# A change to a kernel

A Trainium2 kernel in raw Bass. Each change is traced through the code before it is run; then its result is given, and at the end why.

## The inputs

From the reference program:

~~~python
kernel_name = 'mk_perceiver_d1_seqx_r8_099cb9'
~~~

The reference program's inputs, by name, type and shape:

~~~text
x: float32 [8, 32, 512]
ctx_4096: float32 [8, 512, 512]
L0_xattn_Wq: float32 [1536, 512]
L0_xattn_Wk: float32 [384, 512]
L0_xattn_Wv: float32 [384, 512]
L0_xattn_Wo: float32 [512, 1536]
L0_attn_wq_a: float32 [192, 512]
L0_attn_q_norm_w: float32 [192]
L0_attn_wq_b: float32 [6144, 192]
L0_attn_wkv_a: float32 [128, 512]
L0_attn_kv_norm_w: float32 [64]
L0_attn_wkv_b: float32 [8192, 64]
L0_attn_wo: float32 [512, 4096]
L0_ffn_weight: float16 [512, 512]
L0_ffn_bias: float16 [1, 512]
~~~

## The kernel

This version passes the check below. Parts that the changes do not touch are left out, as marked.

~~~python
from contextlib import ExitStack
import numpy as np
import concourse.bass as bass
from concourse import mybir
ALU = mybir.AluOpType
ACT = mybir.ActivationFunctionType
AX = mybir.AxisListType
F32 = mybir.dt.float32
F32R = mybir.dt.float32r
F16 = mybir.dt.float16
P = 128
B, S, D = 8, 32, 512
TOK = B * S
TT = TOK // P
KC = D // P
CTX = 512
H, KV, HD = 16, 4, 96
G = H // KV
KVD = KV * HD
KEYS = CTX + S
HALF = KEYS // 2
NK = KVD // P
NV = CTX // P
NU = NK + NV
OT = H * HD // P
OG = OT // KV
XSCALE = 1.0 / float(np.sqrt(np.float32(HD)))
NH, NOPE, ROPE, VD = 32, 128, 64, 128
QL, KL = 192, 64
QB = QL - P
LAT = QL + KL + ROPE
MSCALE = 1.0 / float(np.sqrt(np.float32(NOPE + ROPE)))
LN_EPS, RMS_EPS = 1e-5, 1e-6
PAIRS = (B - 4) // 2
WARM = 5
B_PROJ, B_S, B_LAT, B_PAIR = 0, 2, 4, 6
B_TURN, B_OUT = 6, 7
NPAIR = NH // 2
RC = NH // 2 * ROPE
NQUAD = NH // 4
HP = NPAIR // 2
PARTNER = [i ^ 16 for i in range(32)]
def is_first(b):
    return isinstance(b, int) and b == 0
def left(b):
    return B - 1 - b if isinstance(b, int) else B
def each_batch(engine, step):
    step(0, 0)
    with engine.Fori(0, PAIRS) as i:
        for u in (1, 2):
            step(2 * i + u, u % 2)
    for b in range(2 * PAIRS + 1, B):
        step(b, b % 2)
def blocks_of(j):
    out, r = [], 0
    while r < P:
        head, at = divmod(P * j + r, HD)
        n = min(HD - at, P - r)
        out.append((r, head, at, n))
        r += n
    return out
def bits(halves):
    return halves.bitcast(F32)
def build(nc, A, out):
    with ExitStack() as ctx:
        def sb(name, shape, dt=F32, scope=ctx):
            return scope.enter_context(nc.sbuf_tensor(name, shape, dt))
        def sem(name):
            return ctx.enter_context(nc.semaphore(name))
        def overlay(region, nbytes, *groups):
            made = []
            for group in groups:
                with ExitStack() as scope:
                    made.append([sb(n, s, d, scope) for n, s, d in group])
            sb(region, [P, nbytes // 4])
            return made
        ps = ctx.enter_context(nc.psum_tensor("ps", [P, 8, 512], F32))
        xs = sb("xs", [P, TT, D])
# ... lines 79 to 87 left out
        bias = sb("bias", [P, D], F16)
# ... lines 89 to 95 left out
        (wq,), (kt1, v1, qc1, vlst, pt4), (wah, wal, was, mraw1, mraw2), (wo3, wf16, wf), (wc3,) = overlay(
            "r_wq", 32768,
            [("wq", [P, KC, H * HD], F32)],
            [("kt1", [HD, 2, KV, KEYS], F32R), ("v1", [P, NV + 1, KVD], F32), ("qc1", [HD, 2, H, S], F32R),
             ("vlst", [P, TT, KVD], F32), ("pt4", [P, P], F32)],
            [("wah", [P, NH, KL], F32R), ("wal", [P, NH, KL], F32R), ("was", [P, NH, KL], F32R),
# ... lines 102 to 104 left out
        (raw,), (woxr1,), (woxl1,), (qlah, qlal, qlbh, qlbl), (x3h, x3l) = overlay(
            "r_raw", 8192,
            [("raw", [P, KC, CTX], F32)], [("woxr1", [P, 4, D], F32)], [("woxl1", [P, 4, D], F32R)],
            [("qlah", [P, TOK], F32R), ("qlal", [P, TOK], F32R), ("qlbh", [P, TOK], F32R), ("qlbl", [P, TOK], F32R)],
            [("x3h", [P, KC, TOK], F32R), ("x3l", [P, KC, TOK], F32R)])
# ... lines 110 to 159 left out
        rope_scratch = nc.dram_tensor("rope_scratch", [2, 3, P, RC], F32, kind="Internal").ap()
        vlat = nc.dram_tensor("vlat_scratch", [TOK, KVD], F32, kind="Internal").ap()
        QPARTS = H * HD // 512
# ... lines 163 to 175 left out
        s_xn = sem("s_xn")
        s_xn_turned, s_xnT, s_xnT_low = sem("s_xn_turned"), sem("s_xnT"), sem("s_xnT_low")
# ... lines 178 to 183 left out
        s_k_high = sem("s_k_high")
        s_k_out, s_v_out = sem("s_k_out"), sem("s_v_out")
        s_keys = sem("s_keys")
        s_latent_keys = [sem(f"s_latent_keys{par}") for par in range(2)]
        s_latent_values = [sem(f"s_latent_values{par}") for par in range(2)]
        s_q_high, s_q_low = sem("s_q_high"), sem("s_q_low")
        s_scores, s_negmax, s_exps, s_probs, s_turned, s_probsT, s_probsT_lat, s_attended, s_attended_lat, s_placed = (
            sem(n) for n in ("s_scores", "s_negmax", "s_exps", "s_probs", "s_turned", "s_probsT", "s_probsT_lat",
                             "s_attended", "s_attended_lat", "s_placed"))
        s_wox_high, s_wox_low = sem("s_wox_high"), sem("s_wox_low")
        s_half_high, s_half_split, s_out_split = (
            sem(n) for n in ("s_half_high", "s_half_split", "s_out_split"))
        s_product = sem("s_product")
        s_residual = sem("s_residual")
        s_absorb_raw, s_absorb_out = sem("s_absorb_raw"), sem("s_absorb_out")
        s_absorbed, s_absorbed_high, s_absorbed_low = (
            sem(n) for n in ("s_absorbed", "s_absorbed_high", "s_absorbed_low"))
        s_rope_high, s_rope_low, s_rope_saved = sem("s_rope_high"), sem("s_rope_low"), sem("s_rope_saved")
        s_latents, s_squares, s_normed = sem("s_latents"), sem("s_squares"), sem("s_normed")
        s_latT, s_latT_high, s_latT_low = sem("s_latT"), sem("s_latT_high"), sem("s_latT_low")
        s_keyT, s_keyT_out, s_key_partner = sem("s_keyT"), sem("s_keyT_out"), sem("s_key_partner")
        s_queries, s_query_lat, s_rope_read = (
            sem(n) for n in ("s_queries", "s_query_lat", "s_rope_read"))
        s_mla_scores, s_mla_masked, s_mla_max, s_mla_shifted, s_mla_exps, s_mla_inverse, s_mla_probs, s_mla_probsT = (
            sem(n) for n in ("s_mla_scores", "s_mla_masked", "s_mla_max", "s_mla_shifted", "s_mla_exps",
                             "s_mla_inverse", "s_mla_probs", "s_mla_probsT"))
        s_weighted, s_weighted_high, s_weighted_low = (
            sem(n) for n in ("s_weighted", "s_weighted_high", "s_weighted_low"))
        s_combined, s_combined_high, s_combined_low = (
            sem(n) for n in ("s_combined", "s_combined_high", "s_combined_low"))
        s_wf_exact = sem("s_wf_exact")
        s_out = sem("s_out")
        mv = small[:, 0:4].rearrange("p (t c) -> p t c", t=TT)
        bns = small[:, 4:16].rearrange("p (t c) -> p t c", t=TT)
        va, sd, rr, nt = (small[:, 16 + 4 * i:20 + 4 * i] for i in range(4))
# ... lines 219 to 224 left out
        NPRO = NK + H * HD // P + TT
        QTILES = H * HD // P
        def cbank(p):
            if p < 6 or p == 8:
                return B_PAIR + p % 2
            return B_LAT + (p + (p > 8)) % 2
        def pbank(t):
            return B_PAIR + 1 - t
        def xbank(q):
            return 2 * (q % 2)
        def ybank(q):
            return 2 * (q % 2) + 1
        def of_batch(x, h, j):
            return x[:, HP * h:HP * h + HP, :].rearrange("p a (t j s) -> p j t a s", t=TT, j=4)[:, j]
        def kbank(b, par, j):
            return B_PROJ + (j if is_first(b) else (par + j) % 2)
        def sbank(g):
            return B_S + 2 * (g % 2)
        def latents_turned(g):
            return ps[:, sbank(g) + 1, HALF:HALF + P]
        def probs(g, first, last):
            return pr[:, S * g + first:S * g + last]
        def last_turned(i):
            return ps[:, (B_PROJ + 1, B_LAT)[i], 0:TOK].rearrange("p (k c) -> p k c", k=2)
        OPIECES = 1 + OG
        def vbank(b, par, i):
            return B_S + 1 if is_first(b) and i == 0 else B_PROJ + (par + NK + i) % 2
        KDMA, LKDMA = 16 * 6, 16 * 2
        @block.sync
        def _(sp):
            for k in range(KC):
                sp.dma_start(wst[:, 0, k, :], A["wkT"][:, k, :]).then_inc(s_wk[k], 16)
            sp.dma_start(wst[:, 1], A["wvT"]).then_inc(s_wv, 16)
            sp.dma_start(xs[:], A["x"].rearrange("(t p) d -> p t d", p=P)).then_inc(s_x, 16)
            for i in range(QPARTS):
                c = slice(512 * i, 512 * i + 512)
                sp.dma_start(wq[:, :, c], A["wqT"][:, :, c]).then_inc(s_wq[i], 16)
            def context(b):
                sp.wait_ge(s_ctx_low, KC * b)
                for k in range(KC):
                    sp.dma_start(raw[:, k, :], A["ctxT"][b][:, k, :]).then_inc(s_ctx[k], 16)
            def keys(b, par):
                for j in range(NK):
                    sp.wait_ge(s_k_out, NK * b + j + 1)
                    for r, g, at, n in blocks_of(j):
                        sp.dma_start(bits(kt[par][at:at + n, :, g, S:KEYS]),
                                     bits(kst[r:r + n, :, j, :])).then_inc(s_keys, 16)
            def latent_keys(b, par):
                for half in range(2):
                    sp.dma_start(bits(kt[par][:, half, :, 0:S]),
                                 bits(klat[:, half, :, bass.ds(S * b, S)])).then_inc(s_latent_keys[par], 16)
            def latent_values(b, par):
                for g in range(KV):
                    c = slice(HD * g, HD * g + HD)
                    sp.dma_start(vv[par][S * g:S * g + S, NV, c], vlat[bass.ds(S * b, S), c]
                                 ).then_inc(s_latent_values[par], 16)
# ... lines 281 to 301 left out
            def out_weights(n):
                sp.dma_start(woxr[n][:], A["woxT"][:, 4 * n:4 * n + 4, :]).then_inc(s_wox[n], 16)
            def rope_load(c):
                sp.dma_start(rope_raw[c][:], A["wqr"][c]).then_inc(s_rope_raw[c], 16)
            def rope_save(c):
                sp.wait_ge(s_rope_low, c + 1)
                sp.dma_start(rope_scratch[0, c], bits(rope_hi[c])).then_inc(s_rope_saved, 16)
                sp.dma_start(rope_scratch[1, c], bits(rope_lo[c][:])).then_inc(s_rope_saved, 16)
# ... lines 310 to 349 left out
            sp.wait_ge(s_rope_saved, 96)
            first, second = slice(0, NH // 2), slice(NH // 2, NH)
            for i, whole in enumerate((wrh, wrl)):
                for c, r in enumerate((first, second)):
                    sp.dma_start(bits(whole[:, r, :].rearrange("p h c -> p (h c)")), rope_scratch[i, c]
                                 ).then_inc(s_wr, 16)
            for i in range(2):
                for j, r in enumerate((first, second)):
                    sp.dma_start(bits(wrs[QB * i:QB * i + QB, r, :].rearrange("p h c -> p (h c)")),
                                 rope_scratch[i, 2, QB * j:QB * j + QB]).then_inc(s_wr, 16)
            sp.dma_start(wvn[:], A["wvn"]).then_inc(s_wvn, 16)
            sp.wait_ge(s_product, TT)
            sp.dma_start(wo0[:], A["wob"][:, 0:8, :]).then_inc(s_wo[0], 16)
            sp.dma_start(wo1[:], A["wob"][:, 8:16, :]).then_inc(s_wo[1], 16)
            sp.wait_ge(s_latents, TT)
            sp.dma_start(wo2[:], A["wob"][:, 16:24, :]).then_inc(s_wo[2], 16)
            sp.wait_ge(s_weighted, 1)
            sp.dma_start(wo3[:], A["wob"][:, 24:32, :]).then_inc(s_wo[3], 16)
            sp.dma_start(wf16[:], A["wfT"]).then_inc(s_wf, 16)
            for t in range(TT):
                sp.wait_ge(s_residual, 2 * TT + t + 1)
                sp.dma_start(out[P * t:P * t + P, :], xs[:, t, :]).then_inc(s_out, 16)
            sp.wait_ge(s_out, 16 * TT)
        @block.gpsimd
        def _(pool):
            def low(b, par, k):
                pool.wait_ge(s_ctx_high, KC * b + k + 1)
                pool.tensor_tensor(hl[par][:, k, :], raw[:, k, :], hh[par][:, k, :],
                                   ALU.subtract).then_inc(s_ctx_low, 1)
            def queries(b, par):
                pool.tensor_copy(qc[par][:, 0], qT[:, :, bass.ds(b * S, S)]).then_inc(s_q_high, 1)
            pool.memset(kpT[:], 0.0).then_inc(s_zeroed, 1)
            pool.memset(v0[:, NV, :], 0.0).then_inc(s_zeroed, 1)
            for k in range(KC):
                pool.wait_ge(s_wv_high, k + 1)
                pool.tensor_tensor(wvl[:, k, :], wst[:, 1, k, :], wvh[:, k, :], ALU.subtract).then_inc(s_wv_split, 1)
            for m in range(QTILES):
                c = slice(P * (m % 4), P * (m % 4) + P)
                pool.wait_ge(s_wq_high, m + 1)
                pool.tensor_tensor(hl1[:, :, c], wq[:, :, P * m:P * m + P], hh1[:, :, c],
                                   ALU.subtract).then_inc(s_wq_low, 1)
            pool.wait_ge(s_wq_low, QTILES)
            pool.memset(v1[:, NV, :], 0.0).then_inc(s_zeroed, 1)
            pool.wait_ge(s_q_high, 1)
            queries(1, 1)
            def ahead_of(b, par):
                if left(b) >= 2:
                    for k in range(KC):
                        low(b + 2, par, k)
                    pool.wait_ge(s_scores, KV * (b + 1))
                    queries(b + 2, par)
            def rope_low(c):
                pool.wait_ge(s_rope_high, c + 1)
                pool.tensor_tensor(rope_lo[c][:], rope_raw[c][:], rope_hi[c], ALU.subtract).then_inc(s_rope_low, 1)
            def wox_low(first, last):
                for i in range(first, last):
                    pool.wait_ge(s_wox_high, i + 1)
                    n, at = i // 4, i % 4
                    pool.tensor_tensor(woxl[n][:, at, :], woxr[n][:, at, :], woxh[n][:, at, :],
                                       ALU.subtract).then_inc(s_wox_low, 1)
            def half_low(i):
                c = slice(OT // 2 * i, OT // 2 * i + OT // 2)
                pool.wait_ge(s_half_high, i + 1)
                pool.tensor_tensor(ol[:, c, 0:P], outT[:, c, 0:P], oh[:, c, 0:P], ALU.subtract
                                   ).then_inc(s_half_split, 1)
            def beside(b, par):
                ahead_of(b, par)
                if is_first(b):
                    rope_low(0)
                    rope_low(1)
                if left(b) == 2:
                    rope_low(2)
# ... lines 422 to 426 left out
            def stat(tile):
                return tile.unsqueeze(2).to_broadcast([P, 16, 32])
            def shift(u):
                sc = pm[:, u, :].rearrange("p (a t) -> p a t", a=16)
                pool.wait_ge(s_mla_max, u + 1)
                pool.tensor_tensor(sc, sc, stat(mmx[u]), ALU.subtract).then_inc(s_mla_shifted, 1)
            def norm(u):
                sc = pm[:, u, :].rearrange("p (a t) -> p a t", a=16)
                pool.wait_ge(s_mla_inverse, u + 1)
                pool.tensor_tensor(sc, sc, stat(msum[u]), ALU.mult).then_inc(s_mla_probs, 1)
            shift(0)
            shift(1)
            norm(0)
            norm(1)
            shift(2)
            shift(3)
            norm(2)
            norm(3)
        @block.scalar
        def _(act):
            for k in range(KC):
                act.dma_start(raw[:, k, :], A["ctxT"][0][:, k, :]).then_inc(s_ctx[k], 16)
            for k in range(KC):
                act.wait_ge(s_ctx[k], 16)
                act.copy(hh0[:, k, :], raw[:, k, :]).then_inc(s_ctx_high, 1)
            act.dma_start(ident[:], A["ident"]).then_inc(s_const, 16)
            act.dma_start(ropek[:], A["ropek"]).then_inc(s_const, 16)
            act.dma_start(ropeq[:], A["ropeq"]).then_inc(s_const, 16)
            act.dma_start(cap[:], A["cap"]).then_inc(s_const, 16)
            act.dma_start(qnw[:], A["qnw"].partition_broadcast(P)).then_inc(s_const, 16)
            act.dma_start(kvnw[:], A["kvnw"].partition_broadcast(P)).then_inc(s_const, 16)
            act.dma_start(bias[:], A["bias"].partition_broadcast(P)).then_inc(s_const, 16)
            def root(n, lo, hi):
                act.wait_ge(s_var, n)
                act.activation(sd[:, lo:hi], va[:, lo:hi], ACT.Sqrt).then_inc(s_sd, 1)
            def rms_root(n, t):
                act.wait_ge(s_var, n)
                act.activation(sdb[:, 2 * t:2 * t + 2], vb[:, 2 * t:2 * t + 2], ACT.Sqrt).then_inc(s_sd, 1)
            def wox_high(first, last):
                for i in range(first, last):
                    n, at = i // 4, i % 4
                    if at == 0:
                        act.wait_ge(s_wox[n], 16)
                    if i == 4:
                        act.wait_ge(s_q_low, B)
                    if i == 8:
                        act.wait_ge(s_keys, KDMA * B)
                    act.copy(woxh[n][:, at, :], woxr[n][:, at, :]).then_inc(s_wox_high, 1)
            def half_high(i):
                if i == 0:
                    act.wait_ge(s_scores, KV * (B - 1))
                c = slice(OT // 2 * i, OT // 2 * i + OT // 2)
                act.copy(oh[:, c, 0:P], outT[:, c, 0:P]).then_inc(s_half_high, 1)
            def rope_high(c):
                act.wait_ge(s_rope_raw[c], 16)
                act.copy(rope_hi[c], rope_raw[c][:]).then_inc(s_rope_high, 1)
            def turn_out(n, bank, dst, first=0, last=TT):
                for t in range(first, last):
                    act.wait_ge(s_xn_turned, TT * n + t + 1)
                    act.copy(dst[:, :, P * t:P * t + P],
                             ps[:, bank + t, :].rearrange("p (k c) -> p k c", k=KC)).then_inc(s_xnT, 1)
            def v_out(b, par, i):
                n = NU * b + NK + i
                act.wait_ge(s_projected, n + 1)
                act.copy(vv[par][:, i, :], ps[:, vbank(b, par, i), 0:KVD]).then_inc(s_v_out, 1)
# ... lines 492 to 517 left out
            def k_high(b, par, j):
                if j == 0:
                    act.wait_ge(s_keys, KDMA * b)
                act.wait_ge(s_projected, NU * b + j + 1)
                act.copy(kst[:, 0, j, :], ps[:, kbank(b, par, j), :]).then_inc(s_k_high, 1)
            def exps(n, g):
                act.wait_ge(s_negmax, n + 1)
                act.activation(probs(g, 0, KEYS).rearrange("p (a k) -> p a k", a=2), ps[:, sbank(g):sbank(g) + 2, 0:HALF], ACT.Exp,
                               bias=nm[:, g:g + 1], accum_out=rs[:, g:g + 1]).then_inc(s_exps, 1)
            k_high(1, 1, 0)
            exps(0, 0)
# ... lines 529 to 565 left out
            def absorbed_high(m):
                bank = B_S if m % 2 == 0 else B_PAIR
                act.wait_ge(s_absorbed, m + 1)
                act.copy(wah[:, 8 * m:8 * m + 8, :],
                         ps[:, bank, :].rearrange("p (h c) -> p h c", h=8)).then_inc(s_absorbed_high, 1)
                act.copy(was[0:QB, 8 * m:8 * m + 8, :],
                         ps[0:QB, bank + 1, :].rearrange("p (h c) -> p h c", h=8)).then_inc(s_absorbed_high, 1)
            def latent_squares(t):
                act.wait_ge(s_latents, t + 1)
                act.activation(xn[:, t, 0:QL], ps[:, B_LAT + t, 0:QL], ACT.Square,
                               accum_out=ssq[:, 2 * t:2 * t + 1]).then_inc(s_squares, 1)
                act.activation(xn[:, t, QL:QL + KL], ps[:, B_LAT + t, QL:QL + KL], ACT.Square,
                               accum_out=ssq[:, 2 * t + 1:2 * t + 2]).then_inc(s_squares, 1)
            def absorb_out(m):
                act.wait_ge(s_absorb_raw, m + 1)
                bank = B_S if m % 2 == 0 else B_PAIR
                for i in range(2):
                    act.copy(mraw[m][:, 2 * i:2 * i + 2, :],
                             ps[:, bank + i, 0:2 * QL].rearrange("p (a q) -> p a q", a=2)).then_inc(s_absorb_out, 1)
# ... lines 585 to 603 left out
            def key_out():
                act.wait_ge(s_keyT, 1)
                act.copy(kpT[:, 0:2], ps[:, B_LAT, :].rearrange("p (a t) -> p a t", a=2)).then_inc(s_keyT_out, 1)
            def query_lat(q):
                act.wait_ge(s_queries, 2 * q + 2)
                act.copy(qlat[:, 2 * q:2 * q + 2, :],
                         ps[:, xbank(q), :].rearrange("p (i c) -> p i c", i=2)).then_inc(s_query_lat, 1)
            def latent_exps(w):
                act.wait_ge(s_mla_shifted, w + 1)
                act.activation(pm[:, w, :], pm[:, w, :], ACT.Exp, scale=MSCALE).then_inc(s_mla_exps, 1)
            def combined_high(p):
                act.wait_ge(s_combined, p + 1)
                act.copy(wc[p // 4][:, 2 * (p % 4), :], ps[:, cbank(p), :]).then_inc(s_combined_high, 1)
            def weighted_high(h):
                act.wait_ge(s_weighted, h + 1)
                for j in range(4):
                    act.copy(of_batch(och, h, j),
                             ps[:, j, :].rearrange("p (t a s) -> p t a s", t=TT, a=HP)).then_inc(s_weighted_high, 1)
            query_lat(0)
            absorbed_high(3)
            query_lat(1)
            key_out()
            query_lat(2)
            query_lat(3)
            combined_high(0)
            query_lat(4)
            combined_high(1)
            combined_high(2)
            combined_high(3)
            query_lat(5)
            latent_exps(0)
            query_lat(6)
            latent_exps(1)
            query_lat(7)
            combined_high(4)
            combined_high(5)
            weighted_high(0)
            combined_high(6)
            combined_high(7)
            combined_high(8)
            latent_exps(2)
            combined_high(9)
            latent_exps(3)
            for p in range(10, 13):
                combined_high(p)
            weighted_high(1)
            for p in range(13, NPAIR):
                combined_high(p)
            root(6, 0, 1)
            turn_out(2, B_PROJ, x3h, 0, 1)
            root(7, 1, 2)
            for i in range(2):
                act.wait_ge(s_xn_turned, 2 * TT + 2 + i)
                act.copy(x3h[:, 2 * i:2 * i + 2, P:TOK], last_turned(i)).then_inc(s_xnT, 1)
        @block.vector
        def _(dve):
            chain = [0, 0]
            def link(ins):
                chain[0] += 1
                ins.then_inc(s_link, 1)
                dve.wait_ge(s_link, chain[0] + chain[1])
            def inverse_root(n, lo, hi, cols=(va, sd, rr, nt)):
                va, sd, rr, nt = (c[:, lo:hi] for c in cols)
                dve.wait_ge(s_sd, n)
                link(dve.reciprocal(rr, sd))
                if hi - lo == 1:
                    link(dve.scalar_tensor_tensor(out=nt, in0=va, scalar=rr, in1=rr, op0=ALU.mult, op1=ALU.mult))
                else:
                    link(dve.tensor_tensor(nt, rr, rr, ALU.mult))
                    link(dve.tensor_tensor(nt, nt, va, ALU.mult))
                link(dve.tensor_scalar(nt, nt, -0.5, 1.5, ALU.mult, ALU.add))
                link(dve.tensor_tensor(rr, rr, nt, ALU.mult))
            def stats(t):
                link(dve.bn_stats(bns[:, t, :], xs[:, t, :]))
                link(dve.bn_aggr(mv[:, t, :], bns[:, t, :]))
            def normalise(n, lo, hi):
                dve.tensor_scalar(va[:, lo:hi], mv[:, lo:hi, 1], LN_EPS, None, ALU.add).then_inc(s_var, 1)
                inverse_root(n, lo, hi)
                for t in range(lo, hi):
                    dve.tensor_scalar(xn[:, t, :], xs[:, t, :], mv[:, t, 0:1], rr[:, t:t + 1],
                                      ALU.subtract, ALU.mult).then_inc(s_xn, 1)
            def high(b, par, k):
                dve.wait_ge(s_ctx[k], 16 * (b + 1))
                dve.tensor_copy(hh[par][:, k, :], raw[:, k, :]).then_inc(s_ctx_high, 1)
            def turn_low(n, bank, hi, lo, first=0, last=TT):
                for t in range(first, last):
                    c = slice(P * t, P * t + P)
                    dve.wait_ge(s_xnT, TT * n + t + 1)
                    dve.tensor_tensor(lo[:, :, c], ps[:, bank + t, :].rearrange("p (k c) -> p k c", k=KC), hi[:, :, c],
                                      ALU.subtract).then_inc(s_xnT_low, 1)
            def k_low(b, par, j):
                dve.wait_ge(s_k_high, NK * b + j + 1)
                dve.tensor_tensor(kst[:, 1, j, :], ps[:, kbank(b, par, j), :], kst[:, 0, j, :], ALU.subtract
                                  ).then_inc(s_k_out, 1)
# ... lines 698 to 704 left out
            def wv_high(k):
                dve.tensor_copy(wvh[:, k, :], wst[:, 1, k, :]).then_inc(s_wv_high, 1)
# ... lines 707 to 714 left out
            def wq_high(m):
                if m >= 4:
                    dve.wait_ge(s_lat_units, NK + m - 3)
                if m % 4 == 0:
                    dve.wait_ge(s_wq[m // 4], 16)
                c = slice(P * (m % 4), P * (m % 4) + P)
                dve.tensor_copy(hh1[:, :, c], wq[:, :, P * m:P * m + P]).then_inc(s_wq_high, 1)
# ... lines 722 to 737 left out
            def query_low(b, par):
                dve.wait_ge(s_q_high, b + 1)
                dve.tensor_tensor(qc[par][:, 1], qT[:, :, bass.ds(b * S, S)], qc[par][:, 0], ALU.subtract
                                  ).then_inc(s_q_low, 1)
            query_low(0, 0)
            query_low(1, 1)
            def o_out(b, first, last):
                n, c = last - first, bass.ds(S * b, S)
                o = ps[:, B_OUT, P * first:P * last].rearrange("p (g h s) -> p g h s", g=n, s=S)
                to = outT[:, OG * first:OG * last, c].rearrange("p (g h) s -> p g h s", g=n)
                dve.tensor_copy(to[0:HD], o[0:HD, :, 0:OG]).then_inc(s_placed, 1)
                for i in range(OG):
                    dve.tensor_copy(to[HD:P, :, i], o[32 * i:32 * i + 32, :, OG]).then_inc(s_placed, 1)
            def o_split(g):
                dve.wait_ge(s_placed, OPIECES * (B + g))
                c = slice(OG * g, OG * g + OG)
                link(dve.tensor_copy(oh[:, c, P:TOK], outT[:, c, P:TOK]))
                dve.tensor_tensor(ol[:, c, P:TOK], outT[:, c, P:TOK], oh[:, c, P:TOK], ALU.subtract
                                  ).then_inc(s_out_split, 1)
            def largest_negated(n, g):
                dve.wait_ge(s_scores, n + 1)
                dve.tensor_reduce(nm[:, g:g + 1], ps[:, sbank(g):sbank(g) + 2, 0:HALF], AX.XY, ALU.max, negate=True
                                  ).then_inc(s_negmax, 1)
            def scaled(n, g):
                dve.wait_ge(s_exps, n + 1)
                link(dve.reciprocal(ri[:, g:g + 1], rs[:, g:g + 1]))
                p = probs(g, 0, KEYS)
                dve.tensor_scalar(p, p, ri[:, g:g + 1], None, ALU.mult).then_inc(s_probs, 1)
            def residual(t):
                dve.wait_ge(s_product, t + 1)
                dve.tensor_tensor(xs[:, t, :], xs[:, t, :], ps[:, B_PROJ + t, :], ALU.add).then_inc(s_residual, 1)
                dve.wait_ge(s_residual, t + 1)
                stats(t)
            largest_negated(0, 0)
# ... lines 772 to 828 left out
            def absorbed_low(m):
                absorbed_low_first(m)
                absorbed_low_rest(m)
            def absorbed_low_first(m):
                bank, r = B_S if m % 2 == 0 else B_PAIR, slice(8 * m, 8 * m + 8)
                dve.wait_ge(s_absorbed_high, 2 * m + 1)
                dve.tensor_tensor(wal[:, r, :], ps[:, bank, :].rearrange("p (h c) -> p h c", h=8),
                                  wah[:, r, :], ALU.subtract).then_inc(s_absorbed_low, 1)
            def absorbed_low_rest(m):
                bank, r = B_S if m % 2 == 0 else B_PAIR, slice(8 * m, 8 * m + 8)
                dve.wait_ge(s_absorbed_high, 2 * m + 2)
                dve.tensor_tensor(was[QB:P, r, :], ps[0:QB, bank + 1, :].rearrange("p (h c) -> p h c", h=8),
                                  was[0:QB, r, :], ALU.subtract).then_inc(s_absorbed_low, 1)
            def rms(t):
                dve.wait_ge(s_squares, 2 * t + 2)
                link(dve.tensor_scalar(vb[:, 2 * t:2 * t + 1], ssq[:, 2 * t:2 * t + 1], 1.0 / QL, RMS_EPS,
                                       ALU.mult, ALU.add))
                dve.tensor_scalar(vb[:, 2 * t + 1:2 * t + 2], ssq[:, 2 * t + 1:2 * t + 2], 1.0 / KL, RMS_EPS,
                                  ALU.mult, ALU.add).then_inc(s_var, 1)
                inverse_root(4 + t, 2 * t, 2 * t + 2, (vb, sdb, rrb, ntb))
            def both(cols):
                return cols.unsqueeze(1).to_broadcast([P, 2, KL])
            for t in range(TT):
                rms(t)
                lat, scale = ps[:, B_LAT + t, :], rrb[:, 2 * t:2 * t + 1]
                dve.scalar_tensor_tensor(out=ql[:, t, 0:P], in0=lat[:, 0:P], scalar=scale, in1=qnw[:, 0:P],
                                         op0=ALU.mult, op1=ALU.mult).then_inc(s_normed, 1)
                dve.scalar_tensor_tensor(out=ql[:, t, P:P + 2 * QB].rearrange("p (d c) -> p d c", d=2),
                                         in0=both(lat[:, P:QL]), scalar=scale, in1=both(qnw[:, P:QL]),
                                         op0=ALU.mult, op1=ALU.mult).then_inc(s_normed, 1)
                if t == 0:
                    absorbed_low(0)
# ... lines 861 to 876 left out
            for t in range(TT):
# ... lines 878 to 880 left out
                dve.tensor_tensor(turned[:, 0], r[0], r[1], ALU.subtract).then_inc(s_normed, 1)
                dve.tensor_tensor(turned[:, 1], r[2], r[3], ALU.add).then_inc(s_normed, 1)
            def rope(q):
                dve.wait_ge(s_queries, 2 * q + 1)
                y = ps[:, ybank(q), :].rearrange("p (a s) -> p a s", s=S)
                cos, sin = (ropeq[:, i:i + 1, :].to_broadcast([P, 2 * B, S]) for i in range(2))
                dve.tensor_tensor(qpe[:, 2 * q:2 * q + 2, :].rearrange("p i (b s) -> p (i b) s", s=S), y, cos,
                                  ALU.mult).then_inc(s_rope_read, 1)
                dve.tensor_tensor(qsn[:, 2 * q:2 * q + 2, :].rearrange("p i (b s) -> p (i b) s", s=S), y, sin,
                                  ALU.mult).then_inc(s_rope_read, 1)
            def mask(u):
                dve.wait_ge(s_mla_scores, u // 2 + 1)
                dve.tensor_tensor(ptm[:, u, :].rearrange("p (a q) -> p a q", a=16),
                                  ps[:, B_LAT + u % 2, :].rearrange("p (a q) -> p a q", a=16),
                                  cap[:].unsqueeze(1).to_broadcast([P, 16, 32]), ALU.min).then_inc(s_mla_masked, 1)
            def largest(u):
                dve.wait_ge(s_mla_masked, u + 1)
                link(dve.transpose(pm[:, u, :], ptm[:, u, :]))
                dve.tensor_reduce(mmx[u], pm[:, u, :].rearrange("p (a t) -> p a t", a=16), AX.X, ALU.max
                                  ).then_inc(s_mla_max, 1)
            def total(u):
                dve.wait_ge(s_mla_exps, u + 1)
                link(dve.tensor_reduce(msum[u], pm[:, u, :].rearrange("p (a t) -> p a t", a=16), AX.X, ALU.add))
                dve.reciprocal(msum[u], msum[u]).then_inc(s_mla_inverse, 1)
            def back(u):
                dve.wait_ge(s_mla_probs, u + 1)
                dve.transpose(ptm[:, u, :], pm[:, u, :]).then_inc(s_mla_probsT, 1)
            def combined_low(p):
                dve.wait_ge(s_combined_high, p + 1)
                at = 2 * (p % 4)
                dve.tensor_tensor(wc[p // 4][:, at + 1, :], ps[:, cbank(p), :], wc[p // 4][:, at, :],
                                  ALU.subtract).then_inc(s_combined_low, 1)
            def weighted_low(h):
                for j in range(4):
                    dve.wait_ge(s_weighted_high, 4 * h + j + 1)
                    dve.tensor_tensor(of_batch(ocl, h, j), ps[:, j, :].rearrange("p (t a s) -> p t a s", t=TT, a=HP),
                                      of_batch(och, h, j), ALU.subtract).then_inc(s_weighted_low, 1)
# ... lines 918 to 961 left out
            dve.wait_ge(s_wf, 16)
            dve.tensor_copy(wf[:], wf16[:]).then_inc(s_wf_exact, 1)
            for t in range(TT):
                dve.wait_ge(s_product, TT + t + 1)
                dve.tensor_tensor(xs[:, t, :], xs[:, t, :], ps[:, pbank(t), :], ALU.add).then_inc(s_residual, 1)
                dve.wait_ge(s_residual, TT + t + 1)
                stats(t)
                dve.tensor_scalar(xn[:, t, :], xs[:, t, :], mv[:, t, 0:1], None, ALU.subtract).then_inc(s_xn, 1)
                dve.tensor_scalar(va[:, t:t + 1], mv[:, t:t + 1, 1], LN_EPS, None, ALU.add).then_inc(s_var, 1)
                if t == 0:
                    inverse_root(6, 0, 1)
                    turn_low(2, B_PROJ, x3h, x3l, 0, 1)
                    link(dve.tensor_tensor(xs[:, 0, :], xs[:, 0, :], bias[:], ALU.add))
            def finish(t):
                dve.wait_ge(s_product, 2 * TT + t + 1)
                dve.scalar_tensor_tensor(out=xs[:, t, :], in0=ps[:, B_S + t, :], scalar=rr[:, t:t + 1],
                                         in1=xs[:, t, :], op0=ALU.mult, op1=ALU.add).then_inc(s_residual, 1)
            finish(0)
            for i in range(2):
                c = slice(2 * i, 2 * i + 2)
                dve.wait_ge(s_xnT, 2 * TT + 2 + i)
                dve.tensor_tensor(x3l[:, c, P:TOK], last_turned(i), x3h[:, c, P:TOK], ALU.subtract).then_inc(s_xnT_low, 1)
            inverse_root(7, 1, 2)
            link(dve.tensor_tensor(xs[:, 1, :], xs[:, 1, :], bias[:], ALU.add))
            finish(1)
        @block.tensor
        def _(pe):
            def three(o, stationary, moving, first, last):
                (wh, wl), (mh, ml) = stationary, moving
                for i, (w, m) in enumerate(((wh, mh), (wl, mh), (wh, ml))):
                    mm = pe.matmul(o, w, m, start=first and i == 0, stop=last and i == 2)
                return mm
            def project(b, par, first, last):
                for step in range(first, last):
                    u, k = step // KC, step % KC
                    bank = kbank(b, par, u) if u < NK else vbank(b, par, u - NK)
                    if not is_first(b) and step < KC:
                        pe.wait_ge(s_ctx_low, KC * b + KC)
                    if is_first(b) and u == NK:
                        pe.wait_ge(s_wv_split, k + 1)
# ... lines 1002 to 1032 left out
            def turn(n, bank, first=0, last=TT):
                for t in range(first, last):
                    pe.wait_ge(s_xn, TT * n + t + 1)
                    for k in range(KC):
                        tr = pe.transpose(ps[:, bank + t, P * k:P * k + P], xn[:, t, P * k:P * k + P], ident[:])
                    tr.then_inc(s_xn_turned, 1)
# ... lines 1039 to 1045 left out
            project(0, 0, (NU - 1) * KC, NU * KC)
            pe.wait_ge(s_xnT_low, TT)
            for m in range(NPRO):
                if m >= 4:
# ... lines 1050 to 1083 left out
            def wox(t, first, last):
# ... lines 1085 to 1094 left out
                if last == OT:
                    mm.then_inc(s_product, 1)
            def attended(b, par, g):
                n, last = KV * b + g, left(b) == 0
# ... lines 1099 to 1115 left out
            def attended_lat(par, g):
                return pe.matmul(ps[0:HD, B_OUT, P * g:P * g + P], vv[par][:, NV, HD * g:HD * g + HD], pt4[:],
                                 start=False, stop=True, skip_group_check=True)
            def attended_lats(b, par):
                pe.wait_ge(s_probsT_lat, b + 1)
                pe.wait_ge(s_latent_values[par], 32 * (b + 2 - par))
                for g in range(KV):
                    mm = attended_lat(par, g)
                mm.then_inc(s_attended_lat, 1)
# ... lines 1125 to 1191 left out
            def absorb(m):
                bank = B_S if m % 2 == 0 else B_PAIR
                pe.wait_ge(s_absorb_out, 2 * m + 2)
                for i in range(4):
                    pe.transpose(ps[:, bank, P * i:P * i + P], mraw[m][:, i, 0:P], ident[:])
                    tr = pe.transpose(ps[0:QB, bank + 1, P * i:P * i + P], mraw[m][:, i, P:QL], ident[:])
                tr.then_inc(s_absorbed, 1)
            def latents(t):
                if t == 0:
                    pe.wait_ge(s_wa, 32)
                pe.wait_ge(s_xnT, TT + t + 1)
                for k in range(KC):
                    mm = pe.matmul(ps[:, B_LAT + t, 0:LAT], xnT[:, k, P * t:P * t + P], wa[k],
                                   start=(k == 0), stop=(k == KC - 1))
                mm.then_inc(s_latents, 1)
            def turn_queries(t):
                pe.wait_ge(s_normed, 2 * t + 2)
                pe.transpose(ps[:, B_PROJ, P * t:P * t + P], ql[:, t, 0:P], ident[:])
                tr = pe.transpose(ps[:, B_PROJ, TOK + P * t:TOK + P * t + P], ql[:, t, P:P + 2 * QB], ident[:])
                if t == TT - 1:
                    tr.then_inc(s_latT, 1)
            def turn_keys():
                pe.wait_ge(s_normed, 4 * TT)
                for t in range(TT):
                    pe.transpose(ps[:, B_LAT, P * t:P * t + P], kp[:, t, 0].rearrange("p d c -> p (d c)"), ident[:])
                    tr = pe.transpose(ps[:, B_LAT, TOK + P * t:TOK + P * t + P],
                                      kp[:, t, 1].rearrange("p d c -> p (d c)"), ident[:])
                tr.then_inc(s_keyT, 1)
            def block(w, heads):
                return w[:, heads, :].rearrange("p h c -> p (h c)")
            def queries(q):
                if q % 2 == 0:
                    pe.wait_ge(s_absorbed_low, 2 * (q // 2 + 1))
                if q == 1:
                    pe.wait_ge(s_absorbed_low, 6)
                if q >= 2:
                    pe.wait_ge(s_rope_read, 2 * (q - 1))
                    pe.wait_ge(s_query_lat, q - 1)
                for bank, (wh, wl, ws) in ((ybank(q), (wrh, wrl, wrs)), (xbank(q), (wah, wal, was))):
                    for i in range(2):
                        r = slice(4 * q + 2 * i, 4 * q + 2 * i + 2)
                        o = ps[:, bank, TOK * i:TOK * i + TOK]
                        three(o, (block(wh, r), block(wl, r)), (qlah[:], qlal[:]), True, False)
                        pe.matmul(o, block(ws, r), qlbh[:], start=False, stop=False)
                        mm = pe.matmul(o, block(ws, r), qlbl[:], start=False, stop=True)
                    mm.then_inc(s_queries, 1)
            def latent_scores(h):
                pe.wait_ge(s_query_lat, 4 * h + 4)
                pe.wait_ge(s_rope_read, 2 * (4 * h + 4))
                pe.wait_ge(s_key_partner, 1)
                if h == 1:
                    pe.wait_ge(s_mla_masked, 2)
                for t in range(TT):
                    for part, moving in enumerate((qlat, qpe, qsn)):
                        for j in range(4):
                            at = P * t + S * j
                            for odd in range(2):
                                r = slice(KL * odd, KL * odd + KL)
                                mm = pe.matmul(ps[S * j:S * j + S, B_LAT + odd, TOK * t:TOK * t + TOK],
                                               kpT[r, part, at:at + S], moving[r, HP * h:HP * h + HP, at:at + S],
                                               start=(part == 0), stop=(part == 2))
                mm.then_inc(s_mla_scores, 1)
            def combine(p):
                if 2 <= p < 6 or p > 10:
                    pe.wait_ge(s_combined_low, p - 1)
                if p == 8:
                    pe.wait_ge(s_combined_low, 5)
                if p in (9, 10):
                    pe.wait_ge(s_combined_low, p - 2)
                if p == 0:
                    pe.wait_ge(s_wvn, 16)
                    pe.wait_ge(s_absorbed_low, 8)
                if p == 6:
                    pe.wait_ge(s_mla_masked, 4)
                if p % 4 == 0:
                    pe.wait_ge(s_wo[p // 4], 16)
                for odd in range(2):
                    h = 2 * p + odd
                    mm = pe.matmul(ps[KL * odd:KL * odd + KL, cbank(p), :], wvn[:, h, :], wo[h // 8][:, h % 8, :],
                                   start=True, stop=True)
                mm.then_inc(s_combined, 1)
            def weighted(h):
                pe.wait_ge(s_mla_probsT, 2 * h + 2)
                if h == 0:
                    pe.wait_ge(s_query_lat, NQUAD)
                    pe.wait_ge(s_rope_read, 2 * NQUAD)
                else:
                    pe.wait_ge(s_weighted_low, 4)
                for t in range(TT):
                    for odd in range(2):
                        for j in range(4):
                            r = slice(S * j, S * j + S)
                            mm = pe.matmul(ps[KL * odd:KL * odd + KL, j, TOK * t:TOK * t + TOK], kp[r, t, 0, 0, :],
                                           ptm[r, 2 * h + odd, TOK * t:TOK * t + TOK], start=True, stop=True)
                mm.then_inc(s_weighted, 1)
            def product(h, t, first, last):
                c = slice(P * t, P * t + P)
                pe.wait_ge(s_weighted_low, 4 * h + 4)
                if h == 0 and first == 0:
                    pe.wait_ge(s_combined_low, 6 + 3 * t)
                for p in range(HP * h + first, HP * h + last):
                    pe.wait_ge(s_combined_low, p + 1)
                    w, at = wc[p // 4], 2 * (p % 4)
                    mm = three(ps[:, pbank(t), :], (och[:, p, c], ocl[:, p, c]), (w[:, at, :], w[:, at + 1, :]),
                               p == 0, p == NPAIR - 1)
                if HP * h + last == NPAIR:
                    mm.then_inc(s_product, 1)
            absorb_raw(0)
            absorb_raw(1)
# ... lines 1301 to 1304 left out
            latents(1)
            absorb_raw(2)
            absorb_raw(3)
            turn_queries(0)
            turn_queries(1)
            absorb(2)
            absorb(3)
            pe.wait_ge(s_wr, 16 * 8)
            pe.wait_ge(s_latT_high, 2)
            pe.wait_ge(s_latT_low, 2)
            queries(0)
            queries(1)
            turn_keys()
            queries(2)
            queries(3)
            combine(0)
            queries(4)
            combine(1)
            latent_scores(0)
            combine(2)
            combine(3)
            for q in range(5, NQUAD):
                queries(q)
            combine(4)
            latent_scores(1)
            combine(5)
            weighted(0)
            combine(6)
            combine(7)
            combine(8)
            product(0, 0, 0, 4)
            combine(9)
            combine(10)
            product(0, 0, 4, HP)
            combine(11)
            combine(12)
            product(0, 1, 0, 4)
            weighted(1)
            combine(13)
            combine(14)
            product(0, 1, 4, HP)
            combine(15)
            for t in range(TT):
                if t == 1:
# ... lines 1349 to 1353 left out
            pe.wait_ge(s_wf_exact, 1)
            def feed(t, half, k):
                return pe.matmul(ps[:, B_S + t, :], half[:, k, P * t:P * t + P], wf[:, k, :],
                                 start=(k == 0 and half is x3h), stop=(k == KC - 1 and half is x3l))
            pe.wait_ge(s_xnT, 2 * TT + 1)
            for k in range(KC):
                feed(0, x3h, k)
            pe.wait_ge(s_xnT_low, TT + 1)
            for k in range(KC):
                mm = feed(0, x3l, k)
            mm.then_inc(s_product, 1)
            pe.wait_ge(s_xn, 3 * TT)
            for k in range(KC):
                tr = pe.transpose(last_turned(k // 2)[:, k % 2], xn[:, 1, P * k:P * k + P], ident[:])
                if k % 2:
                    tr.then_inc(s_xn_turned, 1)
            for k in range(KC):
                if k % 2 == 0:
                    pe.wait_ge(s_xnT, 2 * TT + 2 + k // 2)
                feed(1, x3h, k)
            for k in range(KC):
                if k % 2 == 0:
                    pe.wait_ge(s_xnT_low, TT + 2 + k // 2)
                mm = feed(1, x3l, k)
            mm.then_inc(s_product, 1)
def lay_out(a):
    f = {k: np.ascontiguousarray(v) for k, v in a.items()}
    def chunks(w):
        return w.T.reshape(KC, P, w.shape[0]).transpose(1, 0, 2)
    def packed(w):
        w = np.concatenate([w[:, :OG], w[:, OG].reshape(KV, OG, HD // OG, D)], 2)
        return w.reshape(OT, P, D).transpose(1, 0, 2)
    turn = np.concatenate([np.arange(0, ROPE, 2), np.arange(1, ROPE, 2)])
    kva = f["L0_attn_wkv_a"]
    wqb = f["L0_attn_wq_b"].reshape(NH, NOPE + ROPE, QL)
    wkvb = f["L0_attn_wkv_b"].reshape(NH, NOPE + VD, KL)
    swap = np.arange(ROPE).reshape(2, 16, 2).transpose(0, 2, 1).reshape(-1)
    wqr = wqb[:, NOPE:, :][:, swap, :].transpose(2, 0, 1)
    freq = (1.0 / 10000.0 ** (np.arange(0, ROPE, 2, dtype=np.float32) / np.float32(ROPE))).astype(np.float32)
    ang = np.outer(np.arange(S, dtype=np.float32), freq).astype(np.float32)
    cos, sin = np.cos(ang).astype(np.float32), np.sin(ang).astype(np.float32)
    freqs = np.tile(swap // 2, 2)
    sign = np.tile(np.where(swap % 2, -1.0, 1.0), 2).astype(np.float32)
    ropeq = np.stack([cos.T[freqs], sin.T[freqs] * sign[:, None]], 1)
    big = np.finfo(np.float32)
    cap = np.where(np.triu(np.ones((S, S), bool)), big.max, big.min).astype(np.float32)
    d = {
        "x": f["x"].reshape(TOK, D),
        "ctxT": f["ctx_4096"].transpose(0, 2, 1).reshape(B, KC, P, CTX).transpose(0, 2, 1, 3),
        "wkT": chunks(f["L0_xattn_Wk"]), "wvT": chunks(f["L0_xattn_Wv"]), "wqT": chunks(f["L0_xattn_Wq"]),
        "woxT": packed(f["L0_xattn_Wo"].T.reshape(KV, G, HD, D)),
        "waT": chunks(np.concatenate([f["L0_attn_wq_a"], kva[:KL], kva[KL:][turn]])),
        "wqbn": wqb[:, :NOPE, :].transpose(1, 0, 2),
        "wqr": np.stack([wqr[:P, :NH // 2].reshape(P, RC), wqr[:P, NH // 2:].reshape(P, RC),
                         np.concatenate([wqr[P:, :NH // 2].reshape(QB, RC), wqr[P:, NH // 2:].reshape(QB, RC)])]),
        "wkn": wkvb[:, :NOPE, :].transpose(1, 0, 2),
        "wvn": wkvb[:, NOPE:, :].transpose(1, 0, 2),
        "wob": f["L0_attn_wo"].T.reshape(NH, VD, D).transpose(1, 0, 2),
        "wfT": chunks(f["L0_ffn_weight"]),
        "bias": f["L0_ffn_bias"].reshape(D), "qnw": f["L0_attn_q_norm_w"], "kvnw": f["L0_attn_kv_norm_w"],
        "ident": np.eye(P, dtype=np.float32),
        "ropek": np.tile(np.stack([cos, sin], 1), (4, 1, 1)), "ropeq": ropeq, "cap": np.tile(cap, (4, 1)),
    }
    return {k: np.ascontiguousarray(v) for k, v in d.items()}
def kernel(**inputs):
    from concourse import bacc
    from concourse.bass_utils import run_bass_kernel_spmd
    nc = bacc.Bacc("TRN2", target_bir_lowering=False, num_devices=1)
    arrays = lay_out({k: np.asarray(v) for k, v in inputs.items()})
    aps = {k: nc.dram_tensor("in_" + k, v.shape, mybir.dt.from_np(v.dtype), kind="ExternalInput").ap()
           for k, v in arrays.items()}
    out = nc.dram_tensor("out_0", (TOK, D), F32, kind="ExternalOutput").ap()
    build(nc, aps, out)
    r = run_bass_kernel_spmd(nc, [{"in_" + k: v for k, v in arrays.items()}], core_ids=[0])
    return r.results[0]["out_0"].reshape(B, S, D)
~~~

## The check

Each version is built for the chip and then run in the instruction-level simulator with its race detector on. The run must end, and the outputs must be finite and agree with the reference within bounds. A version can fail by a data race, a semaphore race, a deadlock, NaN or inf, wrong values, a read of memory that it has not written, or a refusal by the build. The simulator fills memory that was never written with NaN and refuses most reads of bytes that still belong to an earlier tile.

## Change 1, to the kernel above

~~~diff
--- before.py
+++ after.py
@@ -196,6 +196,8 @@
         s_product = sem("s_product")
         s_residual = sem("s_residual")
         s_absorb_raw, s_absorb_out = sem("s_absorb_raw"), sem("s_absorb_out")
+        s_biased = sem("s_biased")
+        sides = (slice(0, D // 2), slice(D // 2, D))
         s_absorbed, s_absorbed_high, s_absorbed_low = (
             sem(n) for n in ("s_absorbed", "s_absorbed_high", "s_absorbed_low"))
         s_rope_high, s_rope_low, s_rope_saved = sem("s_rope_high"), sem("s_rope_low"), sem("s_rope_saved")
@@ -366,10 +368,11 @@
             sp.wait_ge(s_weighted, 1)
             sp.dma_start(wo3[:], A["wob"][:, 24:32, :]).then_inc(s_wo[3], 16)
             sp.dma_start(wf16[:], A["wfT"]).then_inc(s_wf, 16)
-            for t in range(TT):
-                sp.wait_ge(s_residual, 2 * TT + t + 1)
-                sp.dma_start(out[P * t:P * t + P, :], xs[:, t, :]).then_inc(s_out, 16)
-            sp.wait_ge(s_out, 16 * TT)
+            sp.wait_ge(s_residual, 2 * TT + 1)
+            sp.dma_start(out[0:P, :], xs[:, 0, :]).then_inc(s_out, 16)
+            sp.wait_ge(s_residual, 2 * TT + 3)
+            sp.dma_start(out[P:TOK, sides[1]], xs[:, 1, sides[1]]).then_inc(s_out, 16)
+            sp.wait_ge(s_out, 16 * 3)
         @block.gpsimd
         def _(pool):
             def low(b, par, k):
@@ -442,6 +445,8 @@
             shift(3)
             norm(2)
             norm(3)
+            pool.wait_ge(s_xn, 3 * TT)
+            pool.tensor_tensor(xs[:, 1, :], xs[:, 1, :], bias[:], ALU.add).then_inc(s_biased, 1)
         @block.scalar
         def _(act):
             for k in range(KC):
@@ -625,8 +630,8 @@
             key_out()
             query_lat(2)
             query_lat(3)
+            query_lat(4)
             combined_high(0)
-            query_lat(4)
             combined_high(1)
             combined_high(2)
             combined_high(3)
@@ -655,6 +660,8 @@
             for i in range(2):
                 act.wait_ge(s_xn_turned, 2 * TT + 2 + i)
                 act.copy(x3h[:, 2 * i:2 * i + 2, P:TOK], last_turned(i)).then_inc(s_xnT, 1)
+            act.wait_ge(s_residual, 2 * TT + 2)
+            act.dma_start(out[P:TOK, sides[0]], xs[:, 1, sides[0]]).then_inc(s_out, 16)
         @block.vector
         def _(dve):
             chain = [0, 0]
@@ -982,8 +989,11 @@
                 dve.wait_ge(s_xnT, 2 * TT + 2 + i)
                 dve.tensor_tensor(x3l[:, c, P:TOK], last_turned(i), x3h[:, c, P:TOK], ALU.subtract).then_inc(s_xnT_low, 1)
             inverse_root(7, 1, 2)
-            link(dve.tensor_tensor(xs[:, 1, :], xs[:, 1, :], bias[:], ALU.add))
-            finish(1)
+            dve.wait_ge(s_biased, 1)
+            for i in range(2):
+                dve.wait_ge(s_product, 2 * TT + 2 + i)
+                dve.scalar_tensor_tensor(out=xs[:, 1, sides[i]], in0=ps[:, B_S + 1, sides[i]], scalar=rr[:, 1:2],
+                                         in1=xs[:, 1, sides[i]], op0=ALU.mult, op1=ALU.add).then_inc(s_residual, 1)
         @block.tensor
         def _(pe):
             def three(o, stationary, moving, first, last):
@@ -1261,8 +1271,8 @@
                 if p == 0:
                     pe.wait_ge(s_wvn, 16)
                     pe.wait_ge(s_absorbed_low, 8)
-                if p == 6:
-                    pe.wait_ge(s_mla_masked, 4)
+                if p in (6, 7):
+                    pe.wait_ge(s_mla_masked, p - 3)
                 if p % 4 == 0:
                     pe.wait_ge(s_wo[p // 4], 16)
                 for odd in range(2):
@@ -1317,8 +1327,8 @@
             turn_keys()
             queries(2)
             queries(3)
+            queries(4)
             combine(0)
-            queries(4)
             combine(1)
             latent_scores(0)
             combine(2)
@@ -1326,8 +1336,8 @@
             for q in range(5, NQUAD):
                 queries(q)
             combine(4)
+            combine(5)
             latent_scores(1)
-            combine(5)
             weighted(0)
             combine(6)
             combine(7)
@@ -1367,15 +1377,22 @@
                 tr = pe.transpose(last_turned(k // 2)[:, k % 2], xn[:, 1, P * k:P * k + P], ident[:])
                 if k % 2:
                     tr.then_inc(s_xn_turned, 1)
+            def feed_side(half, k, side):
+                return pe.matmul(ps[:, B_S + 1, side], half[:, k, P:TOK], wf[:, k, side],
+                                 start=(k == 0 and half is x3h and side is sides[0]),
+                                 stop=(k == KC - 1 and half is x3l), skip_group_check=True)
             for k in range(KC):
                 if k % 2 == 0:
                     pe.wait_ge(s_xnT, 2 * TT + 2 + k // 2)
-                feed(1, x3h, k)
+                feed_side(x3h, k, sides[0])
             for k in range(KC):
-                if k % 2 == 0:
-                    pe.wait_ge(s_xnT_low, TT + 2 + k // 2)
-                mm = feed(1, x3l, k)
-            mm.then_inc(s_product, 1)
+                feed_side(x3h, k, sides[1])
+            for side in sides:
+                for k in range(KC):
+                    if k % 2 == 0:
+                        pe.wait_ge(s_xnT_low, TT + 2 + k // 2)
+                    mm = feed_side(x3l, k, side)
+                mm.then_inc(s_product, 1)
 def lay_out(a):
     f = {k: np.ascontiguousarray(v) for k, v in a.items()}
     def chunks(w):
~~~

### Trace

1. Hunks in order.
 - `s_biased` and `sides` (columns 0:256 and 256:512) are new names.
 - The sync engine's tail becomes two output DMAs, gated at `s_residual` 5 and 7, with a final wait of 48 on `s_out`.
 - Pool gains a bias add on `xs[:, 1, :]`.
 - Scalar swaps `query_lat(4)` and `combined_high(0)`, and issues a third output DMA at `s_residual` 6.
 - Vector replaces `finish(1)` by two half-width operations on bank `B_S + 1` = 3.
 - `combine(6)` and `combine(7)` wait on `s_mla_masked` 3 and 4.
 - Tensor moves `queries(4)` before `combine(0)` and `combine(5)` before `latent_scores(1)`.
 - The last feed is split by `sides` inside bank 3.

2. `s_residual` values. `residual(t)` gives 1 and 2, the loop containing `ps[:, pbank(t), :]` gives 3 and 4, `finish(0)` gives 5, and the halves give 6 and 7. All the increments come from Vector. Sync waits for `2 * TT + 1` = 5 before tile 0 and `2 * TT + 3` = 7 before side 1. Scalar waits for 6 before side 0. Each DMA therefore starts after its own bytes are final. While the side 0 DMA reads columns 0:256, Vector may write columns 256:512, which are different bytes.

3. `s_out`: three DMAs of 16 each end at 48, and `sp.wait_ge(s_out, 16 * 3)` waits for the whole sum. The Trainium skill's DMA page warns that an intermediate count does not show which transfer landed; only the full total is used here. The three output regions are disjoint and cover both row blocks.

4. Does Pool change `xs[:, 1, :]` while Vector still needs the old value? In the final loop at t = 1, `stats(1)` runs under `link` and the `xn` operation reads the tile and then increments `s_xn`. The three normalisations give 2, 4 and 6, so `pool.wait_ge(s_xn, 3 * TT)` meets the sixth increment, which completes that last read. The next reader of the tile waits with `dve.wait_ge(s_biased, 1)`. Both inputs are in SBUF, and the fp32 plus fp16 operands are those of the removed Vector add. Pool's own wait for `bias` is not printed; Tensor's wait on `s_const`, needed for its `ident`, is in left-out lines, and `s_xn` would carry it. No printed line contradicts that order.

5. Order of `queries(4)`, `combine(0)`, `query_lat(4)`. `queries(4)` uses banks 0 and 1. It waits for `s_absorbed_low` 6, `s_rope_read` 6 and `s_query_lat` 3, which means quad 2 has been drained from those banks. `query_lat(4)` waits for `s_queries` 10, which is produced before `combine(0)` is needed. `combined_high(0)` follows in the matching order. `queries(4)` needs only `rope(2)` and nothing from `combined_low(0)`, so this swap forms no printed cycle.

6. `combine(5)` uses `cbank(5)` = 7 and waits for `s_combined_low` 4, so `combined_low(3)`, the previous reader of bank 7, is done. Could it block on something that `latent_scores(1)` supplies? That would need Vector to place `mask(2)` before `combined_low(3)`; the Vector order is among the left-out lines. On Scalar, `combined_high(3)` precedes `query_lat(5)`, and therefore anything from `latent_scores(1)`. The printed side gives no cycle.

7. `combine(6)` writes bank 4 and `combine(7)` bank 5. `mask(2)` reads bank `B_LAT + 0` = 4 and makes `s_mla_masked` 3; `mask(3)` reads bank 5 and makes 4. With masks issued by index, `p - 3` gives 3 for p = 6 and 4 for p = 7, so each bank has been drained. `combine(8)` and later ones keep their waits.

8. The accumulation in bank 3. The first matmul is `x3h`, k = 0, `sides[0]`, with start set. By the Trainium skill's PSUM page it clears the written bits over the whole 2 KiB bank for all four quadrants. Side 1 begins with start False, finds clear bits in columns 256:512 and overwrites. Later matmuls on either side add. No second start clears side 0's written bits, so the values are right: each side receives four `x3h` and four `x3l` products. Earlier readers of bank 3 finished before `weighted_low(1)` reached 8, which `product` awaits.

9. `s_product` values. `wox` gives 2, `product` 4, and `feed(0)` 5. The two passes of `for side in sides` give 6 and 7. Vector waits for `2 * TT + 2 + i`, that is 6 then 7. `rr[:, 1:2]` is ready through the links in `inverse_root(7, 1, 2)`.

10. What does Tensor do once `s_product` is 6? It continues at once with `mm = feed_side(x3l, k, side)` for `sides[1]`, four matmuls into `ps[:, B_S + 1, 256:512]`. Their waits are on `s_xnT_low` 4 and 5, both already met for side 0. Vector at i = 0 waits only for `s_product` 6 and reads `ps[:, B_S + 1, 0:256]`. The bytes are disjoint, but both accesses are in bank 3 on all 128 partitions, and no line orders them: Vector does not wait for 7 before this read, and Tensor does not wait for `s_residual` 6 before these writes.

11. Is a column split enough? The PSUM page says it is not. A TensorE write and a VectorE read in one bank and quadrant collide even at disjoint columns, and the rule is to guard by bank and quadrant rather than by address. The printed neighbours follow that: `last_turned` puts its two halves in two banks, `B_PROJ + 1` and `B_LAT`, and the old `finish(1)` read bank 3 only after its last matmul.

12. Does timing hide the overlap? Vector's short chain for `inverse_root(7, 1, 2)` and the wait on `s_biased` may delay the read, possibly past the side 1 matmuls. That is luck of schedule. If Vector is ready first, 6 releases it exactly as Tensor starts side 1.

13. Weighing: the counts, the bias hand-over, the zero region and the reordered combines hold on printed lines, apart from hidden lines such as the wait on `s_const` in step 4 and the Vector order in steps 6 and 7. The one clear fault is the unordered Vector read of bank 3 against Tensor's side 1 writes. The forecast is a PSUM bank conflict reported as a data race. The doubt is whether the detector judges by bank or only by bytes; if only by bytes, the version would pass.

Verdict before the run: it fails with a data race (chance of passing: 40 in 100).

### Result

The version failed with a data race.

~~~text
PsumBankConflict: PSUM bank conflict (core 0): DVE READ(ps) and the earlier PE WRITE(ps) both use PSUM bank 3, partitions 0-31, and nothing orders them: the earlier instruction is PE instruction #1988 and engine DVE is only synchronized with PE instructions through #1984.
Prior Instruction I-4149 :  PE Matmult out=[dt.float32@ps_set+1792:[[4096, 128], [1, 256]]] in=[dt.float32r@wf_set+1792:[[2048, 128], [1, 256]], dt.float32r@x3l_set+896:[[1024, 128], [1, 128]]] start_tensor_calc=False stop_tensor_calc=True tile_size=(128, 128) tile_position=(0, 0)  update:S[s_product]++1
Current Instruction I-1952 : DVE TensorScalarPtr wait:S[s_product]>=6 out=[dt.float32@xs_set+512:[[1024, 128], [1, 256]]] in=[dt.float32@ps_set+1536:[[4096, 128], [1, 256]], dt.float32@small_set+25:[[204, 128], [1, 1]], dt.float32@xs_set+512:[[1024, 128], [1, 256]]] op0=AluOpType.mult reverse0=False op1=AluOpType.add reverse1=False apply_transpose=False is_tensor_scalar_addr=False is_scalar_tensor_tensor=True is_tensor_tensor_scan=False negate_second_output=False  update:S[s_residual]++1
~~~

## Trying a fix

Steps 10 and 11 found it: `s_product` 6 releases the DVE read of bank 3, ordered only through PE #1984, while PE #1988 writes side 1 there. Side 1 needs its own bank; bank 6 keeps the early release, unlike waiting for 7.

~~~diff
--- before.py
+++ after.py
@@ -199,4 +199,5 @@
         s_biased = sem("s_biased")
         sides = (slice(0, D // 2), slice(D // 2, D))
+        side_banks = (B_S + 1, B_PAIR)
         s_absorbed, s_absorbed_high, s_absorbed_low = (
             sem(n) for n in ("s_absorbed", "s_absorbed_high", "s_absorbed_low"))
@@ -993,5 +994,5 @@
             for i in range(2):
                 dve.wait_ge(s_product, 2 * TT + 2 + i)
-                dve.scalar_tensor_tensor(out=xs[:, 1, sides[i]], in0=ps[:, B_S + 1, sides[i]], scalar=rr[:, 1:2],
+                dve.scalar_tensor_tensor(out=xs[:, 1, sides[i]], in0=ps[:, side_banks[i], sides[i]], scalar=rr[:, 1:2],
                                          in1=xs[:, 1, sides[i]], op0=ALU.mult, op1=ALU.add).then_inc(s_residual, 1)
         @block.tensor
@@ -1379,7 +1380,7 @@
                     tr.then_inc(s_xn_turned, 1)
             def feed_side(half, k, side):
-                return pe.matmul(ps[:, B_S + 1, side], half[:, k, P:TOK], wf[:, k, side],
-                                 start=(k == 0 and half is x3h and side is sides[0]),
-                                 stop=(k == KC - 1 and half is x3l), skip_group_check=True)
+                return pe.matmul(ps[:, side_banks[sides.index(side)], side], half[:, k, P:TOK], wf[:, k, side],
+                                 start=(k == 0 and half is x3h),
+                                 stop=(k == KC - 1 and half is x3l))
             for k in range(KC):
                 if k % 2 == 0:
~~~

Side 0 stays in bank 3 and side 1 goes to bank 6, so the released read shares no bank with the remaining matmuls. Vector's last read of bank 6, at `pbank(1)`, precedes the sixth `s_xn` increment, which Tensor awaits. Each bank now needs its own start, so the group check can stay on. The counts are unchanged. The remaining risk is a use of bank 6 in left-out lines or a later hidden fault; a pass is likely. Chance of passing: 90 in 100.

The patched version passed the check.

The pass confirms that separate banks for the two sides close the conflict. The patch cures it: the release at `s_product` 6 stays, no wait is added, and the price is the use of bank 6. The restored group check also accepts one start per bank. The reordered combines and the Pool add ran only together with the rest, so no run proves them singly, and the patched version was not run on a chip.

## Why change 1 failed

The deciding rule is the Trainium skill's PSUM page: guard by bank and quadrant, not by address. In the original kernel `finish(1)` waited for the last matmul into bank 3, so no write to that bank was still to come when Vector read it.

A chip can return wrong data when the accesses overlap: the page measures `PSUM_COLLISION` and wrong reads even at disjoint columns.

The trace in hindsight. The forecast was right, and steps 10 and 11 decided it. Recounted: `s_product` 6 and 7, `s_residual` 5 to 7, `s_out` 48, and `s_mla_masked` 3 and 4 for banks 4 and 5 all hold. The result settles the doubt in step 13: between two engines in PSUM the detector judges by bank and quadrant, not only by bytes. It also bears on step 12: the detector asks for an ordering by semaphores and does not accept one by timing. Step 4's wait on `s_const` and step 6's Vector order rested on left-out lines; the patched version keeps both edits, and its pass in the simulator shows no fault there.

To carry over. When an accumulation is split by columns so that one half can be read early, check whether both halves share a PSUM bank and quadrant: the early semaphore value does not cover the matmuls still to be issued into that bank.
